# A change to a kernel

A Trainium2 kernel in raw Bass. Each change is traced through the code before it is run; then its result is given, and at the end why.

## The inputs

From the reference program:

~~~python
kernel_name = 'mk_adaln_attn_ffn_d1_seqx_r4_a67d91'
~~~

The reference program's inputs, by name, type and shape:

~~~text
x: float32 [32, 64, 256]
fside_Bx8_0: float32 [32, 8]
condB_sharedgateprob: float32 [32]
itok_B_0_2: int32 [32]
L0_cond_Wg: float32 [8, 256, 1024]
L0_cond_Wu: float32 [8, 256, 1024]
L0_cond_Wd: float32 [8, 1024, 256]
L0_cond_Sg: float32 [256, 1024]
L0_cond_Su: float32 [256, 1024]
L0_cond_Sd: float32 [1024, 256]
L0_attn_W_qkv: float32 [256, 768]
L0_attn_b_qkv: float32 [768]
L0_attn_W_out: float32 [256, 256]
L0_attn_b_out: float32 [256]
L0_attn_w_sur: float32 [256]
L0_attn_b_sur: float32 []
L0_attn_threshold: float32 []
L0_cond2_wi: float32 [5, 256, 1024]
L0_cond2_wo: float32 [5, 1024, 256]
L0_cond2_swi: float32 [2, 256, 1024]
L0_cond2_swo: float32 [2, 1024, 256]
L0_cond2_g1: float32 [768, 256]
L0_cond2_g2: float32 [256, 3]
L0_ffn_ln1_w: float32 [256]
L0_ffn_ln1_b: float32 [256]
L0_ffn_ln2_w: float32 [256]
L0_ffn_ln2_b: float32 [256]
L0_ffn_conv_w: float32 [256, 1, 3]
L0_ffn_attn_w: float32 [256, 768]
L0_ffn_proj_w: float32 [256, 256]
L0_ffn_router_w: float32 [256, 4]
L0_ffn_expert_wv: float32 [4, 256, 2048]
L0_ffn_expert_proj: float32 [4, 1024, 256]
~~~

## The kernel

This version passes the check below. Parts that the changes do not touch are left out, as marked.

~~~python
from contextlib import ExitStack
import numpy as np
import concourse.bass as bass
from concourse import mybir
F32 = mybir.dt.float32
F32R = mybir.dt.float32r
BF16 = mybir.dt.bfloat16
I32 = mybir.dt.int32
ALU = mybir.AluOpType
ACT = mybir.ActivationFunctionType
AX_X = mybir.AxisListType.X
P = 128
B, T, D = 32, 64, 256
N = B * T
KC = D // P
H, DH = 16, 16
F = 1024
FC = F // P
# ... lines 19 to 22 left out
NP = N // P
E_COND, E_TYPE, E_SHARED, E_MOE = 8, 5, 2, 4
# ... lines 25 to 58 left out
    def __init__(self, nc, tag):
        self.nc, self.tag, self.held = nc, tag, []
# ... lines 61 to 66 left out
class ExpertStage:
    def __init__(self, nc, ctx, tag, ups):
        self.up = ctx.enter_context(nc.sbuf_tensor(f"{tag}_stage_up", [P, ups, KC, F], F32))
        self.down = ctx.enter_context(nc.sbuf_tensor(f"{tag}_stage_dn", [P, FC, D], F32))
        self.up_loaded = ctx.enter_context(nc.semaphore(f"{tag}_up_loaded"))
        self.dn_loaded = ctx.enter_context(nc.semaphore(f"{tag}_dn_loaded"))
        self.head_loaded = ctx.enter_context(nc.semaphore(f"{tag}_head_loaded"))
    def load_up(self, sp, sources):
        for j, src in enumerate(sources):
            sp.dma_start(self.up[:, j], src).then_inc(self.up_loaded, 16)
    def load_up_head(self, eng, sources):
        for j, src in enumerate(sources):
            eng.dma_start(self.up[:, j, :, 0:HEAD * P], src[:, :, 0:HEAD * P]).then_inc(self.head_loaded, 16)
    def load_up_rest(self, eng, sources):
        for j, src in enumerate(sources):
            eng.dma_start(self.up[:, j, :, HEAD * P:], src[:, :, HEAD * P:]).then_inc(self.up_loaded, 16)
    def load_down(self, sp, source):
        sp.dma_start(self.down[:], source).then_inc(self.dn_loaded, 16)
# ... lines 85 to 120 left out
class StartBeside(Beside):
    paced = True
    QT = 4
    def __init__(self, nc, m, ctx, x, x_hi, x_lo, stage, up, down, weights):
        sem = lambda name: ctx.enter_context(nc.semaphore(f"load_{name}"))
        self.m, self.x_hi, self.x_lo, self.stage, self.up, self.down = m, x_hi, x_lo, stage, up, down
        self.rows = x.rearrange("b t d -> (b t) d").rearrange("(i p) d -> p i d", p=P)
        self.weights = weights
        self.ident_loaded, self.const_loaded, self.small_loaded = sem("ident_loaded"), sem("const_loaded"), sem("small_loaded")
        self.x_loaded = [sem(f"x_loaded{q}") for q in range(self.QT)]
        self.turned, self.rounded, self.copied, self.taken = sem("x_turned"), sem("x_rounded"), sem("x_copied"), sem("x_taken")
        self.gated, self.cleared = sem("gated"), sem("cleared")
        self.x_tok = m.sumT.rearrange("p c n -> p (c n)").rearrange("p (i d) -> p i d", d=D)
# ... lines 134 to 208 left out
class SortBeside(Beside):
    def __init__(self, lists, rows, slots):
        self.lists, self.rows, self.slots = lists, rows, slots
# ... lines 212 to 232 left out
def ffn(nc, m, tag, swiglu, groups, gate, targets, x_hi, x_lo, stage, beside):
    n = sum(g[0] for g in groups)
    ups = 2 if swiglu else 1
    sem = StageSemaphores(nc, tag)
    up_loaded, dn_loaded = stage.up_loaded, stage.dn_loaded
    up_rounded, dn_rounded = sem("up_rounded"), sem("dn_rounded")
# ... lines 239 to 244 left out
    with ExitStack() as s:
        sb = lambda name, shape, dt=F32: s.enter_context(nc.sbuf_tensor(f"{tag}_{name}", shape, dt))
        w_hi = sb("w_hi", [P, ups, KC, F], F32R)
        w_lo = sb("w_lo", [P, ups, KC, F], F32R)
        d_hi = sb("d_hi", [P, FC, D], F32R)
        d_lo = sb("d_lo", [P, FC, D], F32R)
        stage_up, stage_dn = stage.up, stage.down
# ... lines 252 to 260 left out
        with nc.Block() as block:
            @block.sync
            def _(sp):
                beside.sync_early(sp)
                done = 0
                for count, up, down in groups:
                    def load(e, k):
                        sp.wait_ge(up_ready, k * FC)
                        stage.load_up(sp, up(e))
                        sp.wait_ge(dn_ready, k * FC)
                        stage.load_down(sp, down(e))
# ... lines 272 to 305 left out
            def _(pe):
                def up_step(e, st):
# ... lines 308 to 312 left out
                    fs = slice(f * P, (f + 1) * P)
# ... lines 314 to 502 left out
class AttentionWeights:
    def __init__(self, nc, m, ctx, raw, tag, w_qkv, w_out, b_qkv=None, b_out=None, w_sur=None, side=None):
        sb = lambda name, shape: ctx.enter_context(nc.sbuf_tensor(f"{tag}_{name}", shape, F32, side=side))
        rows, col = lambda w: w.rearrange("(k p) n -> p k n", p=P), lambda v: v.rearrange("(k p) -> p k", p=P)
        QK, n = 2 * D, P // 2
        blocks = [(c, r) for c in range(2) for r in range(2)]
        self.wo = sb("wo", [P, KC, D])
        self.loads = [(self.wo[:], rows(w_out))]
        self.m, self.biased = m, b_qkv is not None
        if b_qkv is not None:
            self.bias, self.bo, self.ws = sb("bias", [P, 2 * D]), sb("bo", [P, KC]), sb("ws", [P, KC])
            self.vb = sb("vb", [P, D])
            self.loads += [(self.bo[:], col(b_out)), (self.ws[:], col(w_sur)),
                           (self.vb[:], b_qkv[2 * D:].unsqueeze(0).to_broadcast([P, D]))]
            self.loads += [(self.bias[:].rearrange("p (s c r n) -> p s c r n", s=2, c=2, r=2)[:, :, c, r],
                            b_qkv[0:QK].rearrange("(s r c n) -> s r c n", s=2, c=2, r=2)[:, r, c].unsqueeze(0).to_broadcast([P, 2, n]))
                           for c, r in blocks]
            row = lambda name, n: ctx.enter_context(nc.sbuf_tensor(f"{tag}_{name}", [P, n], F32R, side=side))
            self.vb_hi, self.vb_lo, self.vb_both, self.share = row("vb_hi", D), row("vb_lo", D), row("vb_both", D), row("share", P)
        part = lambda name: ctx.enter_context(nc.sbuf_tensor(f"{tag}_{name}", [P, KC, 3 * D], F32R, side=side))
        self.wq_hi, self.wq_lo = part("wq_hi"), part("wq_lo")
        self.wq = raw.enter_context(nc.sbuf_tensor(f"{tag}_wq", [P, KC, 3 * D], F32, side=side))
        for k in range(KC):
            to = self.wq[:, k, 0:QK].rearrange("p (s c r n) -> p s c r n", s=2, c=2, r=2)
            of = w_qkv[k * P:(k + 1) * P, 0:QK].rearrange("p (s r c n) -> p s r c n", s=2, c=2, r=2)
            self.loads += [(to[:, :, c, r], of[:, :, r, c]) for c, r in blocks]
        self.loads.append((self.wq[:, :, QK:], rows(w_qkv)[:, :, QK:]))
        self.loaded, self.rounded, self.ready = (ctx.enter_context(nc.semaphore(f"{tag}_weights_{name}"))
                                                              for name in ("loaded", "rounded", "ready"))
    def round(self, act):
        act.wait_ge(self.loaded, 16 * len(self.loads))
        if self.biased:
            act.activation(self.share[:], self.m.const[:, C_ONE:C_ONE + 1].to_broadcast([P, P]), ACT.Copy, scale=2.0 / P)
            act.activation(self.vb_hi[:], self.vb[:], ACT.Copy)
        act.activation(self.wq_hi[:], self.wq[:], ACT.Copy).then_inc(self.rounded, 1)
# ... lines 538 to 540 left out
            pool.tensor_tensor(self.vb_lo[:], self.vb[:], self.vb_hi[:], ALU.subtract)
        pool.tensor_tensor(self.wq_lo[:], self.wq[:], self.wq_hi[:], ALU.subtract).then_inc(self.ready, 1)
    def load(self, sp):
# ... lines 544 to 552 stand in the diff
        self.loaded = ctx.enter_context(nc.semaphore("router_loaded"))
        self.res, self.x = sb("res", [P, 2, KC, P]), sb("x", [P, 2, D])
        self.stats, self.mean, self.rstd = sb("stats", [P, 2, 6]), sb("mean", [P, 2, 2]), sb("rstd", [P, 2])
        self.x2, self.xn, self.rows, self.hT = sb("x2", [P, 2, D]), sb("xn", [P, 2, D]), sb("rows", [P, 2, 2 * D]), sb("hT", [P, 2, KC, P])
        self.eps, self.logits = sb("eps", [P, 1]), sb("logits", [P, NP, E_MOE])
        self.best, self.free, self.hot = sb("best", [P, NP]), sb("free", [P, NP]), sb("hot", [P, NP, E_MOE])
    def load(self, sp):
        for dst, src in self.loads:
            sp.dma_start(dst, src, allow_slow_non_contiguous=True).then_inc(self.loaded, 16)
    def choose(self, dve, sem):
        step = [0]
        def link(ins):
            step[0] += 1
            ins.then_inc(sem, 1)
            dve.wait_ge(sem, step[0])
        lg, hot, free, sel = self.logits, self.hot, self.free, self.sel
        link(dve.tensor_reduce(self.best[:], lg[:], AX_X, ALU.max))
        link(dve.tensor_tensor(hot[:], lg[:], self.best[:].unsqueeze(2).to_broadcast([P, NP, E_MOE]), ALU.is_equal))
        link(dve.tensor_scalar(free[:], hot[:, :, 0], -1.0, 1.0, ALU.mult, ALU.add))
        link(dve.tensor_copy(sel[:, :, 0], hot[:, :, 0]))
        for e in range(1, E_MOE):
            link(dve.tensor_tensor(sel[:, :, e], hot[:, :, e], free[:], ALU.mult))
            if e < E_MOE - 1:
                link(dve.tensor_tensor(free[:], free[:], sel[:, :, e], ALU.subtract))
def attention(nc, m, tag, hyper, srcT, resT, w, router=None, stored=None):
    QK, GH = 2 * D, H // 4
    HP = H // 2
# ... lines 580 to 584 left out
    with ExitStack() as s:
        sb = lambda name, shape, dt=F32: s.enter_context(nc.sbuf_tensor(f"{tag}_{name}", shape, dt))
# ... lines 587 to 599 left out
        squared, made, norm_act, norm = (sem(n) for n in ("squared", "made", "norm_act", "norm_steps"))
        bias_joined, copied, turned_sin = sem("bias_joined"), sem("copied"), sem("times_sin")
        with ExitStack() as s1:
# ... lines 603 to 616 left out
            with nc.Block() as block:
# ... lines 618 to 721 left out
                def _(dve):
# ... lines 723 to 775 left out
                    def halve(at):
                        table = m.const[:, C_SPACE:C_SPACE + 2 * H]
# ... lines 778 to 815 left out
                def _(pool):
                    column = v_blk[:].rearrange("p i j g h v -> p (i j g) h v")[:, :, :, DH]
                    pool.tensor_copy(column, half2.unsqueeze(1).to_broadcast([P, NP * 2 * HP, 2])).then_inc(ones_set, 1)
# ... lines 819 to 832 left out
        if hyper:
            lag = dict(turn=0, q_blk=0, k_blk=0, score=0, clamp=1, root_sq=1, root_ln=2, root=2, root_add=2, dist_ln=2,
                       dist=3, mask=3, top=3, shift=3, prob=4, p_turn=4, p_take=4, mix=5, y=5, y_turn=5, y_take=6,
                       out=6, add=6, stretch=0, fetch=3)
            order = dict(tensor="mix out turn p_turn y_turn score",
                         scalar="y_take dist root_ln prob root q_blk root_sq p_take dist_ln",
# ... lines 839 to 849 stand in the diff
        stretched, turned, k_turned, q_taken, k_blocked = (
            sem(n) for n in ("stretched", "turned", "k_turned", "q_taken", "k_blocked"))
        scored, clamped, root_squared, root_logged, rooted = (
# ... lines 853 to 860 left out
        x2_taken, scaled, weighed, totalled, lifted, h_turned, h_taken, routed, kept = (
            sem(n) for n in ("x2_taken", "scaled", "weighed", "totalled", "lifted", "h_turned", "h_taken", "routed", "kept"))
        chosen = sem("chosen")
        with ExitStack() as s2:
            sb2 = lambda name, shape: s2.enter_context(nc.sbuf_tensor(f"{tag}_{name}", shape, F32))
            qT, k_blk = sb2("qT", [P, 2, KC, P]), sb2("k_blk", [P, 2, KC, 2, GH, T])
            u, prob = sb2("u", [P, 2, H, T]), sb2("prob", [P, 2, H, T])
# ... lines 868 to 881 left out
            def wait(eng, s, count):
                if not isinstance(count, int) or count > 0:
                    eng.wait_ge(s, count)
# ... lines 885 to 898 left out
            with nc.Block() as block:
                @block.sync
                def _(sp):
                    def fetch(i, q, nth):
                        wait(sp, mixed, i - 1)
                        sp.dma_start(v_now[:, q], v_blk[:, bass.ds(i, 1)].rearrange("p o j g h v -> p (o j) g h v"))\
                            .then_inc(v_fetched[q], 16)
# ... lines 906 to 911 stand in the diff
                    def bring_x(i, q, nth):
                        wait(sp, totalled, i - 1)
                        sp.dma_start(router.x[:, q], router.x_rows[bass.ds(i * P, P)]).then_inc(x_brought[q], 16)
                    def store(i, q, nth):
                        sp.wait_ge(totalled, i + 1)
                        sp.wait_ge(lifted, i + 1)
                        sp.dma_start(router.table[bass.ds(i * P, P)], router.rows[:, q]).then_inc(stored[q], 16)
                    if not hyper:
                        router.load(sp)
                    run(sp, "sync", dict(bring=bring, fetch=fetch, bring_sum=bring_sum, bring_x=bring_x, store=store))
                @block.tensor
                def _(pe):
                    def turn(i, q, nth):
                        if hyper:
                            pe.wait_ge(stretched, i + 1)
                        else:
                            pe.wait_ge(brought[q], 16 * (nth + 1))
# ... lines 929 to 941 stand in the diff
                    def score_ready(i):
                        pe.wait_ge(q_taken, i + 1)
                        pe.wait_ge(k_blocked, i + 1)
                        wait(pe, clamped if hyper else masked, i)
                    def score(i, q, nth):
                        if isinstance(i, int):
                            score_ready(i)
# ... lines 949 to 953 left out
                    def p_turn(i, q, nth):
                        pe.wait_ge(prob_done, i + 1)
                        wait(pe, p_taken, i)
                        for hp in range(HP):
                            ins = pe.transpose(pT_ps[:, hp * P:(hp + 1) * P],
                                               prob[:, q, 2 * hp:2 * hp + 2].rearrange("p h t -> p (h t)"), m.ident)
                        ins.then_inc(p_turned, 1)
                    def mix(i, q, nth):
                        pe.wait_ge(p_taken, i + 1)
                        pe.wait_ge(v_fetched[q], 16 * (nth + 1))
# ... lines 964 to 971 stand in the diff
                        ins.then_inc(mixed, 1)
                    def y_turn(i, q, nth):
                        pe.wait_ge(y_scaled, i + 1)
                        wait(pe, y_taken, i)
                        wait(pe, added if hyper else x2_taken, i)
                        for c in range(KC):
                            if hyper and not isinstance(i, int) and c == KC - 1:
                                score_ready(i + lag["y_turn"] - lag["score"])
                            ins = pe.transpose(yT_ps[:, c * P:(c + 1) * P], y[:, q, c * P:(c + 1) * P], m.ident)
                        ins.then_inc(y_turned, 1)
                    def out(i, q, nth):
                        pe.wait_ge(y_taken, i + 1)
                        wait(pe, added if hyper else x2_taken, i)
                        if not hyper:
# ... lines 986 to 988 left out
                            for c in range(KC):
                                ins = pe.matmul(o_ps[:, c * P:(c + 1) * P], router.res[:, q, c], m.ident, start=False, stop=(c == KC - 1))
# ... lines 991 to 995 left out
                                                start=(k == 0), stop=(k == KC - 1))
                        ins.then_inc(out_done, 1)
# ... lines 998 to 1012 stand in the diff
                        pe.wait_ge(router.loaded, 16 * len(router.loads))
                    run(pe, "tensor", dict(turn=turn, score=score, p_turn=p_turn, mix=mix, y_turn=y_turn, out=out, h_turn=h_turn, route=route))
                @block.scalar
                def _(act):
                    def take_q(i, q, nth):
                        act.wait_ge(turned, i + 1)
                        wait(act, scored, i - 1)
                        act.activation(qT[:, q].rearrange("p c n -> p (c n)"), qT_ps, ACT.Copy).then_inc(q_taken, 1)
                    def root_square(i, q, nth):
                        act.wait_ge(clamped, i + 1)
                        wait(act, masked, i - 1)
# ... lines 1024 to 1036 left out
                    def exponential(i, q, nth):
                        act.wait_ge(shifted, i + 1)
                        wait(act, p_turned, i - 1)
                        act.activation(prob[:, q], u[:, q], ACT.Exp).then_inc(prob_done, 1)
                    def p_take(i, q, nth):
                        act.wait_ge(p_turned, i + 1)
                        wait(act, mixed, i - 1)
                        act.activation(pT[:, q].rearrange("p h n -> p (h n)"), pT_ps, ACT.Copy).then_inc(p_taken, 1)
                    def y_take(i, q, nth):
                        act.wait_ge(y_turned, i + 1)
                        wait(act, out_done, i - 1)
                        act.activation(yT[:, q].rearrange("p c n -> p (c n)"), yT_ps, ACT.Copy).then_inc(y_taken, 1)
                    def take_x2(i, q, nth):
                        act.wait_ge(out_done, i + 1)
                        wait(act, scaled, i - 1)
                        act.activation(router.x2[:, q], o_ps, ACT.Copy).then_inc(x2_taken, 1)
                    def inverse(i, q, nth):
                        act.wait_ge(averaged, i + 1)
                        wait(act, lifted, i - 1)
                        act.activation(router.rstd[:, q:q + 1], router.mean[:, q, 1:2], ACT.Ln, bias=router.eps[:]).then_inc(logged, 1)
                        act.wait_ge(logged, i + 1)
                        act.activation(router.rstd[:, q:q + 1], router.rstd[:, q:q + 1], ACT.Exp, scale=-0.5).then_inc(rstd_done, 1)
                    def h_take(i, q, nth):
                        act.wait_ge(h_turned, i + 1)
                        wait(act, routed, i - 1)
                        act.activation(router.hT[:, q].rearrange("p c n -> p (c n)"), hT_ps, ACT.Copy).then_inc(h_taken, 1)
# ... lines 1063 to 1067 left out
                def _(dve):
                    def stretch(i, q, nth):
                        wait(dve, turned, i - 1)
# ... lines 1071 to 1075 left out
                    def block_k(i, q, nth):
                        dve.wait_ge(k_turned, i + 1)
                        wait(dve, scored, i - 1)
                        shape = [P, KC * 2, GH, T]
                        dve.tensor_tensor(k_blk[:, q].rearrange("p c j h t -> p (c j) h t"),
                                          kT_ps.rearrange("p (g t) -> p g t", t=T).unsqueeze(2).to_broadcast(shape),
                                          head4.unsqueeze(1).unsqueeze(3).to_broadcast(shape), ALU.mult).then_inc(k_blocked, 1)
                    def clamp(i, q, nth):
# ... lines 1084 to 1090 left out
                    def top(i, q, nth):
# ... lines 1092 to 1126 left out
                    def keep(i, q, nth):
# ... lines 1128 to 1137 left out
                def _(pool):
# ... lines 1139 to 1145 left out
                    def shift(i, q, nth):
# ... lines 1147 to 1149 left out
                    def total(i, q, nth):
# ... lines 1151 to 1160 left out
                    def weigh(i, q, nth):
                        pool.wait_ge(scaled, i + 1)
                        pool.tensor_tensor(router.xn[:, q], router.xn[:, q], router.w[:], ALU.mult).then_inc(weighed, 1)
                    def lift(i, q, nth):
# ... lines 1165 to 1172 left out
class JoinWeights:
    def __init__(self, nc, ctx, g1, g2, ln_w, ln_b, conv_w):
        sb = lambda name, shape: ctx.enter_context(nc.sbuf_tensor(f"join_{name}", shape, F32, side="right"))
        rows, col = lambda w: w.rearrange("(k p) n -> p k n", p=P), lambda v: v.rearrange("(k p) -> p k", p=P)
        self.g1, self.g2 = sb("g1", [P, 3 * KC, D]), sb("g2", [P, KC, 3])
        self.wcol, self.bcol, self.taps = sb("w", [P, KC]), sb("b", [P, KC]), sb("taps", [P, KC, 3])
        self.loads = [(self.g1, rows(g1)), (self.g2, rows(g2)), (self.wcol, col(ln_w)), (self.bcol, col(ln_b)),
                      (self.taps, conv_w.rearrange("(k p) o j -> p k (o j)", p=P))]
        self.loaded = ctx.enter_context(nc.semaphore("join_weights_loaded"))
    def load(self, sp):
        for dst, src in self.loads:
            sp.dma_start(dst[:], src, allow_slow_non_contiguous=True).then_inc(self.loaded, 16)
def join(nc, m, eo_rows, sent, sumT, s0, s1, gate, rope):
# ... lines 1186 to 1198 left out
    with ExitStack() as s:
        sb = lambda name, shape: s.enter_context(nc.sbuf_tensor(f"join_{name}", shape, F32))
        y, first = sb("y", [P, NP, D]), sb("first", [B, D])
        first_T, heavy = sb("first_T", [P, KC, B]), sb("heavy", [P, KC, 3, B])
        lg, top, tot, w = sb("lg", [P, 3, B]), sb("top", [P, B]), sb("tot", [P, B]), sb("gates", [P, 3, B])
# ... lines 1204 to 1218 left out
        with nc.Block() as block:
# ... lines 1220 to 1234 left out
            def _(pe):
# ... lines 1236 to 1253 left out
                def turn(t):
# ... lines 1255 to 1320 left out
            def _(dve):
# ... lines 1322 to 1341 left out
                def mix(t):
# ... lines 1343 to 1379 left out
class Lists:
    def __init__(self, nc, m, sem, sb, sel, experts, banks, room, known_first):
        self.known_first = known_first
        self.m, self.sel, self.experts = m, sel, experts
        self.counted, self.ranked, self.chain = sem("counted"), sem("ranked"), sem("chain")
        self.owned, self.hot_made, self.found, self.listed = sem("owned"), sem("hot_made"), sem("found"), sem("listed")
        self.inverted = sem("inverted")
        self.full = N // SLOT
        self.sums = [sb(f"sums{k}", [P, NP, experts]) for k in range(2)]
        self.more, self.used = sb("more", [P, experts, self.full]), sb("used", [P, experts])
        self.end, self.start = sb("end", [P, experts]), sb("start", [P, experts])
        self.place, self.at = sb("place", [P, NP, experts]), sb("at", [P, NP])
        self.past, self.owner = sb("past", [P, SLOTS, experts]), sb("owner", [P, SLOTS])
        self.halves, self.row_of = sb("halves", [P, NP]), sb("row_of", [P, NP])
        ends = np.cumsum([0, NP * P // 2, NP * (HALF_SLOTS + 1), NP * HALF_SLOTS]).tolist()
        piece = [room[:, i:j] for i, j in zip(ends, ends[1:])]
        self.row_hot = piece[0].bitcast(BF16).rearrange("p (i r) -> p i r", i=NP)
        self.past_half, self.half_hot = (x.rearrange("p (i s) -> p i s", i=NP) for x in piece[1:])
        self.token_hot = sb("token_hot", [P, NP, 2, HALF_SLOTS], BF16)
        self.number = sb("number", [P, HALF_SLOTS])
        self.banks = [bank[:, 0:NP * experts] for bank in banks]
        self.rank_ps, self.count_ps = (bank.rearrange("p (i e) -> p i e", e=experts) for bank in self.banks)
        self.found_ps = banks[0][:, 256:256 + 2 * HALF_SLOTS]
# ... lines 1403 to 1406 left out
    def place_all(self, dve):
        m, experts, full = self.m, self.experts, self.full
# ... lines 1409 to 1443 left out
        dve.tensor_scalar(m.slot_expert[:], self.owner[:], float(experts - 1), None, ALU.min).then_inc(self.owned, 1)
# ... lines 1445 to 1473 left out
    def take(self, dve):
        dve.wait_ge(self.found, 1)
        dve.tensor_scalar(self.number[:], self.found_ps[:, 0:HALF_SLOTS], float(P), float(N), ALU.mult, ALU.add).then_inc(self.inverted, 1)
        dve.wait_ge(self.inverted, 5)
        dve.tensor_tensor(self.number[:], self.number[:], self.found_ps[:, HALF_SLOTS:], ALU.add).then_inc(self.inverted, 1)
        dve.wait_ge(self.inverted, 6)
# ... lines 1480 to 1492 stand in the diff
        self.sent = sent
    def expert(self, sp, s):
        return sp.value_load(self.m.slot_expert[0:1, bass.ds(s, 1)], min_val=0, max_val=self.experts - 1)
    def gather(self, pool, s, q):
        one = self.m.const[:, C_ONE:C_ONE + 1]
        for i in range(SLOT // P):
            k = s * (SLOT // P) + i
            pool.tensor_tensor(self.fence[:, k:k + 1], one, one, ALU.mult)
            pool.indirect_dma_start(self.x_row[:, q, i], None, self.table[:],
# ... lines 1502 to 1508 stand in the diff
        self.load_up(sp, e, s)
        self.load_down(sp, e, s)
# ... lines 1511 to 1516 stand in the diff
        pass
    def sync_late(self, sp):
        pass
# ... lines 1520 to 1527 left out
class LoadLate(Prelude):
    rows_first = True
    def __init__(self, *weights):
        self.weights = weights
    def sync_late(self, sp):
# ... lines 1533 to 1547 stand in the diff
        sp.wait_ge(self.lists.found, 1)
        self.slots.load_down(sp, e, 1)
    def tensor(self, pe):
        self.lists.rank(pe)
        self.lists.find(pe)
    def scalar(self, act):
        self.wait_stored(act)
    def vector(self, dve):
        self.lists.place_all(dve)
        self.lists.spread(dve)
        self.lists.take(dve)
        self.wait_stored(dve)
    def gpsimd(self, pool):
        pool.wait_ge(self.lists.listed, 1)
        self.wait_stored(pool)
        for s in range(2):
            self.slots.gather(pool, s, s)
def routed_ffn(nc, m, tag, swiglu, stage, prelude):
    ups = 2 if swiglu else 1
    n = SLOTS
    HALVES, LAG, UB, HB = SLOT // P, 3, 4, 4
# ... lines 1569 to 1571 left out
    x_loaded, up_loaded, dn_loaded, stored = stage.x_loaded, stage.up_loaded, stage.dn_loaded, stage.sent
    stage_up, stage_dn, x_row = stage.up, stage.down, stage.x_row
    x_turned, x_rounded, x_ready = sem("x_turned"), sem("x_rounded"), sem("x_ready")
    up_rounded, dn_rounded = sem("up_rounded"), pair("dn_rounded")
# ... lines 1576 to 1578 left out
    y_taken, kept = sem("y_taken"), sem("kept")
    dn_half_done, nought_made = sem("dn_half_done"), sem("nought_made")
    with ExitStack() as s_:
        sb = lambda name, shape, dt=F32: s_.enter_context(nc.sbuf_tensor(f"{tag}_{name}", shape, dt))
        w_hi, w_lo = sb("w_hi", [P, ups, KC, F], F32R), sb("w_lo", [P, ups, KC, F], F32R)
# ... lines 1584 to 1588 left out
        if carried:
            keep = sb("keep", [P, 2, HALVES, D])
# ... lines 1591 to 1597 left out
        fs = lambda f: slice(f * P, (f + 1) * P)
# ... lines 1599 to 1608 left out
        with nc.Block() as block:
            @block.sync
            def _(sp):
                def load(s, q):
                    e = stage.expert(sp, s)
                    sp.wait_ge(up_ready, FC * (s - 1))
                    stage.load_up(sp, e, q)
                    sp.wait_ge(dn_ready, FC * (s - 1))
                    stage.load_down(sp, e, q)
# ... lines 1618 to 1620 left out
                with sp.Fori(0, full) as pairs:
                    for u in range(2):
                        load(pairs * 2 + 3 + u, (3 + u) % 2)
                for s in range(3 + 2 * full, n):
                    load(s, s % 2)
                prelude.sync_late(sp)
            @block.gpsimd
# ... lines 1628 to 1634 stand in the diff
                    pool.tensor_tensor(fence[:, q, i], m.const[:, C_ONE:C_ONE + 1], m.const[:, C_ONE:C_ONE + 1], ALU.mult)
                    to = m.slot_token[:, s * HALVES + i:s * HALVES + i + 1]
                    pool.indirect_dma_start(stage.target, bass.IndirectOffsetOnAxis(ap=to, axis=0),
                                            y_row[:, q, i], None, bounds_check=N - 1, oob_is_err=False).then_inc(stored[q], 16)
                def slot(s, nth, q):
                    for f in range(FC):
                        if f == 1 and s + 2 < n:
                            pool.wait_ge(kept if carried else x_ready, s + 1)
# ... lines 1643 to 1656 left out
            def _(pe):
                def turn(s, nth, q):
# ... lines 1659 to 1724 left out
            def _(act):
                def round_x(s, q):
                    act.wait_ge(x_turned, s + 1)
                    act.activation(x_hi[:, q], x_ps[q], ACT.Copy).then_inc(x_rounded, 1)
                def keep_rows(s, q):
                    if not (isinstance(s, int) and s < 2):
                        act.wait_ge(y_taken, s - 1)
                    act.activation(keep[:, q], x_row[:, q, :, D:], ACT.Copy).then_inc(kept, 1)
# ... lines 1733 to 1739 stand in the diff
                def round_dn(s, nth, q, f):
                    if f == 0:
                        act.wait_ge(dn_loaded[q], 16 * (nth + 1))
                    act.activation(d_hi[:, f], stage_dn[:, q, f], ACT.Copy).then_inc(dn_rounded[0], 1)
# ... lines 1744 to 1785 left out
            def _(dve):
                dve.nop().then_inc(h_ready, UB)
# ... lines 1788 to 1791 left out
                def round_dn(s, nth, q, f):
                    if f % 2 == 1:
                        if f == 1:
                            dve.wait_ge(dn_loaded[q], 16 * (nth + 1))
                        dve.tensor_copy(d_hi[:, f], stage_dn[:, q, f]).then_inc(dn_rounded[1], 1)
                        for k in (f - 1, f):
                            dve.wait_ge(dn_rounded[k % 2], FC // 2 * s + k // 2 + 1)
                            dve.tensor_tensor(d_lo[:, k], stage_dn[:, q, k], d_hi[:, k], ALU.subtract).then_inc(dn_ready, 1)
# ... lines 1800 to 1806 left out
                def take(s, nth, q):
                    dve.wait_ge(dn_done, s + 1)
                    if carried:
                        dve.wait_ge(kept, s + 1)
# ... lines 1811 to 1888 left out
def program(nc, a, out):
    with ExitStack() as ctx:
        m = Memory()
        sb = lambda name, shape, dt=F32: ctx.enter_context(nc.sbuf_tensor(name, shape, dt))
# ... lines 1893 to 1896 left out
        m.xT = sb("xT", [P, KC, N])
# ... lines 1898 to 1907 left out
        m.moe_sel = sb("moe_sel", [P, NP, E_MOE])
        scratch = lambda name, rows, width: nc.dram_tensor(name, [rows, width], F32, kind="Internal").ap()
        typed_table, moe_table = scratch("typed_table", N, D), scratch("moe_table", N, 2 * D)
        m.typed_rows = scratch("typed_rows", N, D)
        moe_stored = [ctx.enter_context(nc.semaphore(f"moe_stored{q}")) for q in range(2)]
# ... lines 1913 to 1919 left out
        def load_small(eng, sem):
# ... lines 1921 to 1928 left out
            for dst, src in loads:
                eng.dma_start(dst, src, allow_slow_non_contiguous=True).then_inc(sem, 16)
# ... lines 1931 to 1933 left out
        up = lambda w: (lambda e: w[bass.ds(e, 1)].rearrange("o (k p) f -> p (o k) f", p=P))
        down = lambda w: (lambda e: w[bass.ds(e, 1)].rearrange("o (c p) d -> p (o c) d", p=P))
        one = lambda w: w.unsqueeze(0)
        with ExitStack() as both:
            hyp = AttentionWeights(nc, m, both, both, "hyp", a["L0_attn_W_qkv"], a["L0_attn_W_out"], a["L0_attn_b_qkv"],
                                   a["L0_attn_b_out"], a["L0_attn_w_sur"])
            with ExitStack() as s:
                stage = ExpertStage(nc, s, "cond", 2)
                x_hi = s.enter_context(nc.sbuf_tensor("a_x_hi", [P, KC, N], F32R))
                x_lo = s.enter_context(nc.sbuf_tensor("a_x_lo", [P, KC, N], F32R))
# ... lines 1944 to 1953 left out
        with ExitStack() as s, ExitStack() as right:
            sb = lambda name, shape, dt=F32: s.enter_context(nc.sbuf_tensor(name, shape, dt))
            s0 = sb("s0", [P, KC, N])
            sent = [s.enter_context(nc.semaphore(f"typed_sent{i}")) for i in range(2)]
            second = s.enter_context(ExitStack())
            s1 = second.enter_context(nc.sbuf_tensor("s1", [P, KC, N], F32))
            with ExitStack() as f:
                slots = SlotStage(nc, f, m, "typed", 1, E_TYPE, lambda e: (up(wi)(e),), down(wo), typed_table, m.typed_rows[:], sent,
                                  f.enter_context(nc.semaphore("typed_stored")))
                with ExitStack() as g:
                    stage = ExpertStage(nc, g, "dense", 1)
                    x_hi = g.enter_context(nc.sbuf_tensor("c_x_hi", [P, KC, N], F32R))
                    x_lo = g.enter_context(nc.sbuf_tensor("c_x_lo", [P, KC, N], F32R))
# ... lines 1967 to 1974 left out
                    lists = Lists(nc, m, sem, lambda name, shape, dt=F32: g.enter_context(nc.sbuf_tensor(f"typed_{name}", shape, dt)),
                                  m.type_sel, E_TYPE, [m.bank[1], m.bank[3]], slots.down[:, 1].rearrange("p f d -> p (f d)"), False)
                    ffn(nc, m, "dense", False, groups, None, [s0, s1], x_hi, x_lo, stage, SortBeside(lists, rows, slots))
                    sem.give_back()
                brief = right.enter_context(ExitStack())
                rope = AttentionWeights(nc, m, right, brief, "rope", a["L0_ffn_attn_w"], a["L0_ffn_proj_w"], side="right")
                joining = JoinWeights(nc, brief, a["L0_cond2_g1"], a["L0_cond2_g2"], a["L0_ffn_ln1_w"], a["L0_ffn_ln1_b"],
                                      a["L0_ffn_conv_w"])
                routed_ffn(nc, m, "typed", False, slots, LoadLate(joining, rope))
# ... lines 1984 to 2000 stand in the diff
        'L0_attn_w_sur', 'L0_attn_b_sur', 'L0_attn_threshold', 'L0_cond2_wi', 'L0_cond2_wo', 'L0_cond2_swi',
        'L0_cond2_swo', 'L0_cond2_g1', 'L0_cond2_g2', 'L0_ffn_ln1_w', 'L0_ffn_ln1_b', 'L0_ffn_ln2_w', 'L0_ffn_ln2_b',
        'L0_ffn_conv_w', 'L0_ffn_attn_w', 'L0_ffn_proj_w', 'L0_ffn_router_w', 'L0_ffn_expert_wv', 'L0_ffn_expert_proj']
# ... lines 2004 to 2021 left out
~~~

## The check

Each version is built for the chip and then run in the instruction-level simulator with its race detector on. The run must end, and the outputs must be finite and agree with the reference within bounds. A version can fail by a data race, a semaphore race, a deadlock, NaN or inf, wrong values, a read of memory that it has not written, or a refusal by the build. The simulator fills memory that was never written with NaN and refuses most reads of bytes that still belong to an earlier tile.

## Change 1, to the kernel above

~~~diff
--- before.py
+++ after.py
@@ -544,9 +544,9 @@
         for dst, src in self.loads:
             sp.dma_start(dst, src, allow_slow_non_contiguous=True).then_inc(self.loaded, 16)
 class Router:
-    def __init__(self, nc, ctx, ln_w, ln_b, w_r, x_rows, table, sel):
+    def __init__(self, nc, ctx, ln_w, ln_b, w_r, x_rows, table, sel, first_up):
         sb = lambda name, shape: ctx.enter_context(nc.sbuf_tensor(f"router_{name}", shape, F32))
-        self.x_rows, self.table, self.sel = x_rows, table, sel
+        self.x_rows, self.table, self.sel, self.first_up = x_rows, table, sel, first_up
         self.w, self.b, self.wr = sb("w", [P, D]), sb("b", [P, D]), sb("wr", [P, KC, E_MOE])
         wide = lambda v: v.unsqueeze(0).to_broadcast([P, D])
         self.loads = [(self.w[:], wide(ln_w)), (self.b[:], wide(ln_b)), (self.wr[:], w_r.rearrange("(k p) e -> p k e", p=P))]
@@ -839,11 +839,11 @@
                          vector="stretch clamp y add k_blk top", gpsimd="mask root_add shift", sync="fetch")
         else:
             lag = dict(bring=0, turn=1, q_blk=1, k_blk=1, score=1, clamp=2, top=2, shift=2, prob=2, p_turn=3, p_take=3,
-                       mix=3, y=3, y_turn=4, y_take=4, out=4, fetch=1, bring_sum=3, bring_x=4, x2=4, stats=5, aggr=5, rstd=5,
-                       total=5, norm=5, weigh=5, lift=5, h_turn=6, h_take=6, route=6, keep=6, store=6)
-            order = dict(tensor="y_turn p_turn h_turn out turn mix score route",
-                         scalar="y_take p_take h_take x2 q_blk rstd prob",
-                         vector="clamp stats top aggr k_blk y keep", gpsimd="shift total norm weigh lift",
+                       mix=3, y=3, y_turn=4, y_take=4, out=4, fetch=2, bring_sum=3, bring_x=5, x2=4, stats=5, aggr=5, rstd=5,
+                       total=5, norm=5, weigh=5, lift=5, h_turn=8, h_take=8, route=9, keep=9, store=7)
+            order = dict(tensor="h_turn y_turn p_turn turn out mix route score",
+                         scalar="y_take h_take p_take rstd q_blk x2 prob",
+                         vector="stats clamp top aggr k_blk y keep", gpsimd="shift total norm weigh lift",
                          sync="bring fetch bring_sum bring_x store")
         last = max(lag.values())
         sem = StageSemaphores(nc, tag)
@@ -906,6 +906,8 @@
                     def bring(i, q, nth):
                         wait(sp, turned, i - 1)
                         sp.dma_start(x[:, q], qk[:, bass.ds(i, 1)].rearrange("p o n -> p (o n)")).then_inc(brought[q], 16)
+                        if isinstance(i, int):
+                            router.first_up.load(sp, i - 2)
                     def bring_sum(i, q, nth):
                         wait(sp, out_done, i - 1)
                         sp.dma_start(router.res[:, q], resT[:, :, bass.ds(i * P, P)]).then_inc(sum_brought[q], 16)
@@ -929,13 +931,13 @@
                         chunk = lambda n: x[:, q, n * P:(n + 1) * P]
                         wait(pe, k_blocked, i)
                         if not hyper:
-                            wait(pe, kept, i - 5)
+                            wait(pe, kept, i + lag["turn"] - lag["route"])
                         for c in range(KC):
                             ins = pe.transpose(kT_ps[:, c * P:(c + 1) * P], chunk(KC + c), m.ident)
                         ins.then_inc(k_turned, 1)
                         wait(pe, q_taken, i)
                         if not hyper:
-                            wait(pe, h_taken, i - 4)
+                            wait(pe, h_taken, i + lag["turn"] - lag["h_turn"] + 1)
                         for c in range(KC):
                             ins = pe.transpose(qT_ps[:, c * P:(c + 1) * P], chunk(c), m.ident)
                         ins.then_inc(turned, 1)
@@ -964,8 +966,6 @@
                         wait(pe, y_scaled, i)
                         for hp in range(HP):
                             for j in range(2):
-                                if not hyper and not isinstance(i, int) and (hp, j) == (HP - 1, 1):
-                                    score_ready(i + lag["mix"] - lag["score"])
                                 ins = pe.matmul(y_ps[j * T:(j + 1) * T, hp * 2 * VW:(hp + 1) * 2 * VW],
                                                 pT[:, q, hp, j * T:(j + 1) * T],
                                                 v_now[:, q, j, hp].rearrange("p h v -> p (h v)"), start=True, stop=True)
@@ -998,15 +998,19 @@
                     def h_turn(i, q, nth):
                         pe.wait_ge(lifted, i + 1)
                         wait(pe, h_taken, i)
-                        wait(pe, q_taken, i + 5 if not isinstance(i, int) else min(i + 5, NP))
+                        behind = i + lag["h_turn"] - lag["turn"]
+                        wait(pe, q_taken, behind if not isinstance(i, int) else min(behind, NP))
                         for c in range(KC):
                             ins = pe.transpose(hT_ps[:, c * P:(c + 1) * P], router.rows[:, q, c * P:(c + 1) * P], m.ident)
                         ins.then_inc(h_turned, 1)
                     def route(i, q, nth):
                         pe.wait_ge(h_taken, i + 1)
                         wait(pe, kept, i)
-                        wait(pe, k_blocked, i + 6 if not isinstance(i, int) else min(i + 6, NP))
+                        behind = i + lag["route"] - lag["turn"] + 1
+                        wait(pe, k_blocked, behind if not isinstance(i, int) else min(behind, NP))
                         for c in range(KC):
+                            if not isinstance(i, int) and c == KC - 1:
+                                score_ready(i + lag["route"] - lag["score"])
                             ins = pe.matmul(lg_ps, router.hT[:, q, c], router.wr[:, c], start=(c == 0), stop=(c == KC - 1))
                         ins.then_inc(routed, 1)
                     if not hyper:
@@ -1480,13 +1484,14 @@
         dve.tensor_scalar(self.m.slot_source[:], self.number[:], float(N - 1), None, ALU.min).then_inc(self.listed, 1)
         dve.tensor_scalar(self.m.slot_token[:], self.number[:], 0.0, None, ALU.add)
 class SlotStage:
-    def __init__(self, nc, ctx, m, tag, ups, experts, up, down, table, target, sent, stored):
+    def __init__(self, nc, ctx, m, tag, ups, experts, up, down, table, target, sent, stored, first_up=None):
         sb = lambda name, shape: ctx.enter_context(nc.sbuf_tensor(f"{tag}_{name}", shape, F32))
         pair = lambda name: [ctx.enter_context(nc.semaphore(f"{tag}_{name}{i}")) for i in range(2)]
         self.m, self.experts, self.up_source, self.down_source = m, experts, up, down
         self.ups, self.table, self.target, self.width = ups, table, target, table.shape[1]
         self.fence = sb("gather_fence", [P, HALF_SLOTS])
-        self.up, self.down = sb("stage_up", [P, 2, ups, KC, F]), sb("stage_dn", [P, 2, FC, D])
+        self.up = [sb("stage_up0", [P, ups, KC, F]) if first_up is None else first_up, sb("stage_up1", [P, ups, KC, F])]
+        self.down = sb("stage_dn", [P, 2, FC, D])
         self.x_row = sb("x_row", [P, 2, SLOT // P, self.width])
         self.x_loaded, self.up_loaded, self.dn_loaded = pair("x_loaded"), pair("up_loaded"), pair("dn_loaded")
         self.stored = stored
@@ -1502,7 +1507,7 @@
                                     bass.IndirectOffsetOnAxis(ap=self.m.slot_source[:, k:k + 1], axis=0)).then_inc(self.x_loaded[q], 16)
     def load_up(self, sp, e, q):
         for j, src in enumerate(self.up_source(e)):
-            sp.dma_start(self.up[:, q, j], src).then_inc(self.up_loaded[q], 16)
+            sp.dma_start(self.up[q][:, j], src).then_inc(self.up_loaded[q], 16)
     def load_down(self, sp, e, q):
         sp.dma_start(self.down[:, q], self.down_source(e)).then_inc(self.dn_loaded[q], 16)
     def load_slot(self, sp, s, e):
@@ -1511,6 +1516,16 @@
 def wait_sent(eng, sent):
     for q in range(2):
         eng.wait_ge(sent[q], 16 * (SLOT // P) * ((SLOTS + 1 - q) // 2))
+class FirstUp:
+    def __init__(self, nc, ctx, room, sources):
+        self.loaded = ctx.enter_context(nc.semaphore("moe_first_up_loaded"))
+        self.up = room.rearrange("p (j k f) -> p j k f", j=len(sources), k=KC)
+        self.pieces = [(self.up[:, j, k, c], src[:, k, c]) for j, src in enumerate(sources) for k in range(KC)
+                       for c in (slice(0, F // 2), slice(F // 2, F))]
+    def load(self, sp, n):
+        if 0 <= n < len(self.pieces):
+            dst, src = self.pieces[n]
+            sp.dma_start(dst, src).then_inc(self.loaded, 16)
 class Prelude:
     rows_first = False
     def sync(self, sp):
@@ -1533,15 +1548,17 @@
         for w in self.weights:
             w.load(sp)
 class SortFirst(Prelude):
-    def __init__(self, lists, slots):
-        self.lists, self.slots = lists, slots
+    def __init__(self, lists, slots, first_up):
+        self.lists, self.slots, self.first_up = lists, slots, first_up
     def wait_stored(self, eng):
         for stored in self.slots.stored:
             eng.wait_ge(stored, 16 * (NP // 2))
     def sync_late(self, sp):
         wait_sent(sp, self.slots.sent)
     def sync(self, sp):
-        self.slots.load_slot(sp, 0, 0)
+        self.slots.load_down(sp, 0, 0)
+        sp.wait_ge(self.first_up.loaded, 16 * len(self.first_up.pieces))
+        sp.nop().then_inc(self.slots.up_loaded[0], 16 * self.slots.ups)
         sp.wait_ge(self.lists.owned, 1)
         e = self.slots.expert(sp, 1)
         self.slots.load_up(sp, e, 1)
@@ -1628,7 +1645,7 @@
             def _(pool):
                 def up_lo(s, f, q):
                     pool.wait_ge(up_rounded, FC * s + f + 1)
-                    pool.tensor_tensor(w_lo[:, :, :, fs(f)], stage_up[:, q, :, :, fs(f)], w_hi[:, :, :, fs(f)],
+                    pool.tensor_tensor(w_lo[:, :, :, fs(f)], stage_up[q][:, :, :, fs(f)], w_hi[:, :, :, fs(f)],
                                        ALU.subtract).then_inc(up_ready, 1)
                 def send(s, q, i):
                     pool.wait_ge(y_taken, s + 1 + (i if is_last(s) else 0))
@@ -1733,7 +1750,7 @@
                 def round_up(s, nth, q, f):
                     if f == 0:
                         act.wait_ge(up_loaded[q], 16 * ups * (nth + 1))
-                    act.activation(w_hi[:, :, :, fs(f)], stage_up[:, q, :, :, fs(f)], ACT.Copy).then_inc(up_rounded, 1)
+                    act.activation(w_hi[:, :, :, fs(f)], stage_up[q][:, :, :, fs(f)], ACT.Copy).then_inc(up_rounded, 1)
                 def round_hidden(s, f):
                     act.wait_ge(h_made, FC * s + f + 1)
                     act.activation(h_hi[:, f % HB], up_ps[f % UB][1], ACT.Copy).then_inc(h_rounded, 1)
@@ -1984,17 +2001,19 @@
             join(nc, m, m.typed_rows, sent, m.sumT, s0, s1, joining, rope)
             brief.close()
             second.close()
-            router = Router(nc, s, a["L0_ffn_ln2_w"], a["L0_ffn_ln2_b"], a["L0_ffn_router_w"], typed_table, moe_table, m.moe_sel)
+            wv = a["L0_ffn_expert_wv"]
+            halves = lambda e: tuple(up(wv)(e)[:, :, j * F:(j + 1) * F] for j in range(2))
+            first_up = FirstUp(nc, ctx, m.xT.rearrange("p c n -> p (c n)"), halves(0))
+            router = Router(nc, s, a["L0_ffn_ln2_w"], a["L0_ffn_ln2_b"], a["L0_ffn_router_w"], typed_table, moe_table, m.moe_sel,
+                            first_up)
             attention(nc, m, "rope", False, s0, m.sumT, rope, router, moe_stored)
         with ExitStack() as s:
-            wv = a["L0_ffn_expert_wv"]
-            halves = lambda e: tuple(up(wv)(e)[:, :, j * F:(j + 1) * F] for j in range(2))
             slots = SlotStage(nc, s, m, "moe", 2, E_MOE, halves, down(a["L0_ffn_expert_proj"]), moe_table,
-                              out.rearrange("b t d -> (b t) d"), [s.enter_context(nc.semaphore(f"moe_sent{i}")) for i in range(2)], moe_stored)
+                              out.rearrange("b t d -> (b t) d"), [s.enter_context(nc.semaphore(f"moe_sent{i}")) for i in range(2)], moe_stored, first_up.up)
             sem = StageSemaphores(nc, "moe_sort")
             lists = Lists(nc, m, sem, lambda name, shape, dt=F32: s.enter_context(nc.sbuf_tensor(f"moe_{name}", shape, dt)),
                           m.moe_sel, E_MOE, m.bank[0:2], slots.down[:, 1].rearrange("p f d -> p (f d)"), True)
-            routed_ffn(nc, m, "moe", True, slots, SortFirst(lists, slots))
+            routed_ffn(nc, m, "moe", True, slots, SortFirst(lists, slots, first_up))
             sem.give_back()
 _INS = ['x', 'fside_Bx8_0', 'condB_sharedgateprob', 'itok_B_0_2', 'L0_cond_Wg', 'L0_cond_Wu', 'L0_cond_Wd',
         'L0_cond_Sg', 'L0_cond_Su', 'L0_cond_Sd', 'L0_attn_W_qkv', 'L0_attn_b_qkv', 'L0_attn_W_out', 'L0_attn_b_out',
~~~

### Trace

1. Hunks in order.
- Router gains `first_up`.
- The rope lag/order tables change: fetch 2, bring_x 5, h_turn and h_take 8, route and keep 9, store 7. `last` goes from 6 to 9.
- `bring` also issues one FirstUp DMA when `i` is an int.
- The kept and h_taken waits in `turn` become lag formulas.
- `mix` loses its `score_ready`. `h_turn` and `route` get formulas, and `route` takes over `score_ready`.
- SlotStage's `up` becomes a list of two tensors, the first optionally supplied, and `load_up` indexes it.
- FirstUp is new: 8 DMAs into m.xT on one semaphore.
- SortFirst waits for it and bumps up_loaded[0] from a nop.
- `up_lo` and `round_up` index the list. `program` wires it.

2. Notation: at step t an item with lag L has index t-L, and NP = 16. Is the bank pair kT/lg guarded with the new lags? PE order at step t is h_turn(t-8), y_turn(t-4), p_turn(t-3), turn(t-1), out(t-4), mix(t-3), route(t-9), score(t-1). `turn(t-1)` waits kept ≥ (t-1)+1-9 = t-9, so route items up to t-10 are kept, and route(t-10) is the last one issued. `route(t-9)` waits k_blocked ≥ (t-9)+9 = t, so item t-1 is blocked, the newest turn issued. At t=10: kept ≥ 1, k_blocked ≥ 10. Both directions are covered.

3. Pair qT/hT: `h_turn(t-8)` is first in the step and waits q_taken ≥ t-1, covering turn(t-2), the newest issued. `turn(t-1)` waits h_taken ≥ (t-1)+1-8+1 = t-7, covering h_turn(t-8) just issued. At t=10: q_taken ≥ 9, h_taken ≥ 3. In the tail, t=20, h_turn(12) asks min(19,16)=16, which is reachable. Covered.

4. Does the h_taken wait in `turn` deadlock? ACT order at t: y_take(t-4), h_take(t-8), p_take(t-3), rstd(t-5), q_blk(t-1), x2(t-4), prob(t-2). y_take needs y_turn(t-4) and h_take needs h_turn(t-8); both stand before turn on PE. p_take needs p_turn, also before. No cycle here.

5. Moving rstd ahead of q_blk: rstd(t-5) waits averaged, from aggr at vector step t, after stats, clamp and top(t-2). Scores for t-2 are from PE step t-1, so q_taken(t-1) does not come back to itself through PE step t. rstd also waits lifted ≥ t-6, pool step t-2. The bodies of stats, aggr, top and clamp are left out. stats stood ahead of top in the old order too, so moving it past clamp adds only the question whether stats needs clamp's consumers; the take_x2 line shows x2 ready at ACT step t-1.

6. The removed `score_ready` in mix. In the loop `score` does not wait by itself (`if isinstance(i, int)`). `route(t-9)` now calls `score_ready(i + 9 - 1)`, that is t-1, before its last matmul, and route stands directly before score. It asks q_taken ≥ t, k_blocked ≥ t, masked ≥ t-1. The turn that feeds q_taken and k_blocked precedes route on PE. PE matmuls start in program order, so score is behind those waits. In the prologue and tail score waits for itself. This closes.

7. rows has two buffers, but lift at 5 and h_turn at 8 are three steps apart: lift(t-5) must follow h_turn(t-7), which is PE step t+1. lift's waits are left out. Assuming that it waits by index for h_turned, is there a cycle? PE step t+1 begins with h_turn(t-7), needing lifted ≥ t-6 (pool step t-2), h_taken ≥ t-7 and q_taken ≥ t. Before it, PE step t needs nothing of pool step t. prob(t-2) on ACT step t needs shift(t-2), which precedes total and lift in pool step t. So pool merely lags by one step. store(t-7) at sync step t needs lift from pool step t-2, and lift(t-5) can await that store.

8. Sync order at t: bring(t) waits turned ≥ t-1 (PE t-1); fetch(t-2) waits mixed ≥ t-3, through item t-4 (PE t-1); bring_sum(t-3) needs out through t-5; bring_x(t-5) waits totalled ≥ t-6, pool t-2. total(t-5) gets its x in the same step. No cycle.

9. hT has two buffers: h_take(t-8) waits routed ≥ t-9, through t-10, done at PE t-1. x2: take_x2(t-4) waits scaled ≥ t-5, through t-6, pool step t-1. Fine.

10. FirstUp pieces: 2 j × 2 k × 2 halves = 8, numbered i-2 = 0..7, so `bring` must see int i for 2..9. If the prologue were exactly `last` = 9 steps, i = 9 would be symbolic, piece 7 would never be issued, and the wait for 128 would hang. `run` (885-898) is left out. The body uses q pairs, so a two-step loop over 16 steps needs an even start; 9 rounded up to 10 leaves 6 steps, three pairs. That gives int i = 0..9 and all eight pieces. The printed lines do not decide it, yet the piece numbering fits a start of 10.

11. Memory of FirstUp: m.xT holds 2×2048 = 4096 fp32, 16 KiB per partition; `(j k f)` is 2×2×1024 = 4096. Each dst is [P,512], and src `[:, k, c]` of a half is [P,512]. m.xT belongs to ctx and outlives both stages. The rope call is `attention(nc, m, "rope", False, s0, m.sumT, ...)`; no printed line of it reads xT. Earlier users sit in earlier Blocks. SBUF use falls by 16 KiB in the moe stage.

12. Hand-over: `sp.wait_ge(loaded, 128)` is the full count of all eight DMAs, so the Trainium skill's rule that only the full increment means landed is met. A sync nop then adds 32 to up_loaded[0]; the wait on the same sequencer precedes it, and no sync engine work needs completing. `round_up` waits 32 for nth 0. Slot 2's load into up[0] waits up_ready ≥ 8, after `up_lo` of slot 0, so its increments cannot meet the first wait. A nop with a count above 1 already exists (`dve.nop().then_inc(h_ready, UB)`).

13. List indexing: load_up, up_lo and round_up are converted, and the typed stage makes two [P,1,KC,F] tensors, the same bytes as before. up[0] as a 4-D AP takes `[:, :, :, fs(f)]`. `load_down(0)` writes down[:,0], while Lists scratch uses down[:,1]. `wv` and `halves` are now defined before FirstUp and are still in scope for SlotStage.

14. Weighing: every shared bank and buffer checked has a wait matching the new lags, and no cycle appears. The riskiest new access is the DMA into m.xT consumed by `round_up`, closed by `sp.wait_ge(self.first_up.loaded, 16 * len(self.first_up.pieces))` before the nop. The remaining risk is the unseen `run` with an odd `last`, which would hang at that same wait. A pass is forecast.

Verdict before the run: it passes the check (chance of passing: 78 in 100).

### Result

The version failed with a data race.

~~~text
RaceCondition: Single-core race (core 0)
WRITE(moe_stage_dn) without proper synchronization with prior op READ(router_rows) that updates moe_stored0 to 128, but this WRITE only waited on moe_stored0 >= 112. The prior op is SDMA packets on HWDGE queue of SP (qSPDynamicHW) engines 0,1,2,3,4,5,6,7,8,9,10,11,12,13,14,15 (#245 on engine 0).
Prior Instruction I-10235 :  SP DMACopy wait:S[rope_lifted]>=15 out=[dt.float32@moe_table_set+917504:[[512, 128], [1, 512]]] in=[dt.float32@router_rows_set:[[1024, 128], [1, 512]]] queue=qSPDynamicHW mode=Copy oob_is_err=True cce_op=AluOpType.bypass single_packet=False ant_dge_precooked=True  update:S[moe_stored0]+=16
Current Instruction I-14144 : DVE TensorTensor out=[dt.float32@moe_stage_dn_set+3072:[[4096, 128], [1, 368]]] in=[dt.float32@moe_at_set:[[16, 128], [1, 16], [0, 23]], dt.float32@const_set+708:[[891, 128], [0, 16], [1, 23]]] op=AluOpType.is_ge  update:S[moe_sort_inverted]++1
~~~

## Trying a fix

The READ of router_rows is the last even store of rope: 917504 = 14 * P * 512, so i = 14, bringing moe_stored0 to 8 * 16 = 128. The DVE WRITE had only 112 behind it. Its offset 3072 in moe_stage_dn is 2048 for `slots.down[:, 1]` plus 1024, which is `past_half`. Making `up` a list with slot 0 in m.xT takes 16 KiB out of the stack below stage_dn. By the printed sizes its second half now lies near 24 to 32 KiB, over router_rows near 26 to 30 KiB; stage_up likely lay there before. `SortFirst.vector` calls `wait_stored` only after `take`. DVE needs both full counts before its first scratch write. Waiting before `place_all` covers every list piece; the SP load of slot 1's down follows through `found`.

~~~diff
--- before.py
+++ after.py
@@ -1571,8 +1571,8 @@
         self.wait_stored(act)
     def vector(self, dve):
+        self.wait_stored(dve)
         self.lists.place_all(dve)
         self.lists.spread(dve)
         self.lists.take(dve)
-        self.wait_stored(dve)
     def gpsimd(self, pool):
         pool.wait_ge(self.lists.listed, 1)
~~~

Both semaphores reach 16 * (NP // 2) = 128 from stores issued before the moe block, so the earlier wait cannot form a cycle, and it orders all scratch writes on DVE behind the reads of router_rows. No count or space changes, and later DVE work stays behind the same wait. `load_down(sp, 0, 0)` ends near 24 KiB, below router_rows. A further overlap of the shifted tensors, or a fault in the nop hand-over, could still show. Chance of passing: 86 in 100.

The patched version passed the check.

The pass confirms that waiting for both full store counts before the scratch is written cures the fault; the patched version was not run on a chip. It likely adds more order than needed: if only `spread` writes the scratch, `place_all` could still overlap the last stores, and the patch gives that up. The bodies of both are left out. That `stage_up` lay over `router_rows` before remains the try's guess, marked as likely.

## Why change 1 failed

The rule comes from the message and from the Trainium skill's DMA page: only the full completion count shows that a DMA is done, its reads of SBUF included. The wait after `take` came too late for that, and the passing kernel had the same order of calls; likely address distance alone protected it. The smaller count was likely inherited from total(14), which reuses buffer 0 after store(12). On a chip the store could read overwritten rows and corrupt `moe_table`; `place_all` stands between, but no printed line of it waits for the store (not run).

The trace in hindsight. Step 13 went wrong. It noted "Lists scratch uses down[:,1]" and checked only that `load_down(0)` uses the other half; it did not ask whose bytes those had been. Step 11 had the clue, "SBUF use falls by 16 KiB in the moe stage", and treated it as harmless.

The printed code held the warning: `store` reads `router.rows` by a DMA, no printed wait in `attention` covers the last stores, and `vector` called `wait_stored` last.

Step 11 also leaned on "Earlier users sit in earlier Blocks", which does not settle a DMA still in flight. Step 14's claim that every shared buffer checked was guarded left the stage boundary out. The hang feared in steps 10 and 14 does not occur: the patched version keeps FirstUp and completes. The lag arithmetic of steps 2, 3 and 6 recounts correctly.

To carry over. When a change shrinks, grows, moves or removes an SBUF allocation, check which freed tensors the later ones now cover, and whether the first writes there are ordered after every DMA that may still read or write those bytes. For a compute engine the full count gives that order, by its own wait or through another engine's.
